# A change to a kernel

A Trainium2 kernel in Tile for eight cores. Each change is traced through the code before it is run; then its result is given, and at the end why.

## The inputs

From the reference program:

~~~python
kernel_name = 'mk_seq_postln_d1_jaxref_r8_8c2ba1'
~~~

The reference program's inputs, by name, type and shape, before any split over the cores:

~~~text
L0_attn_tokens: bfloat16 [8, 512, 128]
L0_attn_norm_w: bfloat16 [128]
L0_attn_Wq: bfloat16 [128, 1024]
L0_attn_Wkv: bfloat16 [128, 2048]
L0_attn_Wo: bfloat16 [1024, 128]
L0_attn_q_gamma: bfloat16 [16, 64]
L0_attn_k_gamma: bfloat16 [16, 64]
L0_ffn_rms_w: bfloat16 [128]
L0_ffn_gate_w: bfloat16 [8, 128]
L0_ffn_W1: bfloat16 [8, 128, 512]
L0_ffn_b1: bfloat16 [8, 512]
L0_ffn_W2: bfloat16 [8, 512, 128]
L0_ffn_b2: bfloat16 [8, 128]
~~~

## The kernel

This version passes the check below.

~~~python
import concourse.bass as bass
from concourse import mybir
from concourse.masks import make_identity
F32 = mybir.dt.float32
F16 = mybir.dt.float16
BF16 = mybir.dt.bfloat16
U32 = mybir.dt.uint32
ALU = mybir.AluOpType
ACTF = mybir.ActivationFunctionType
AX = mybir.AxisListType
ET = mybir.EngineType
H = 16
NP = 8
EE = 6000
SHIFT = -0.75
def input_shard_spec():
    return {"L0_attn_tokens": (("core_a", "core_b", "hbm"), None, None)}
class Node:
    __slots__ = ("eng", "dur", "fn", "deps", "prio", "alloc", "uses", "start", "end", "nb", "row", "w", "lag")
    def __init__(self, eng, dur, fn, deps, prio, alloc, uses, nb):
        self.eng, self.dur, self.fn, self.prio = eng, dur, fn, prio
        self.deps = [d for d in deps if d is not None]
        self.alloc, self.uses, self.nb = alloc, uses, nb
        self.row = False
        self.w = 40
        self.start = self.end = None
class Slot:
    def __init__(self, tag):
        self.tag = tag
        self.users = []
        self.tile = None
class Sched:
    def __init__(self, banks):
        self.banks = banks
        self.nodes = []
    def op(self, eng, dur, fn, deps=(), prio=0, alloc=None, uses=(), nb=0, w=40, lag=0):
        alloc = [] if alloc is None else alloc if isinstance(alloc, list) else [alloc]
        n = Node(eng, dur, fn, list(deps), prio, alloc, list(uses), nb)
        n.w = w
        n.lag = lag
        for s in alloc:
            s.users.append(n)
        for s in uses:
            s.users.append(n)
        self.nodes.append(n)
        return n
    def order(self):
        last = {}
        free = {}
        mode = False
        def pick(n):
            got, tm = [], 0
            for s in n.alloc:
                c = []
                for b in self.banks[s.tag]:
                    if b in got:
                        continue
                    o = last.get(b)
                    if o is None:
                        c.append((0, b))
                    elif all(u.end is not None for u in o.users):
                        c.append((max(u.end for u in o.users) + 110, b))
                if not c:
                    return None
                t, b = min(c)
                got.append(b)
                tm = max(tm, t)
            return tm, got
        pend = list(self.nodes)
        done = []
        while pend:
            best = {}
            for n in pend:
                if any(d.end is None for d in n.deps):
                    continue
                t = n.nb
                for d in n.deps:
                    t = max(t, d.end + n.lag + (60 if d.eng == n.eng else 110))
                if n.alloc:
                    r = pick(n)
                    if r is None:
                        continue
                    t = max(t, r[0])
                t = max(t, free.get(n.eng, 0))
                best.setdefault(n.eng, []).append((t, n))
            assert best, "no runnable node"
            choice = None
            for eng, lst in best.items():
                t0 = min(t for t, _ in lst)
                t, n = min(((t, n) for t, n in lst if t <= t0 + n.w), key=lambda v: v[1].prio)
                if choice is None or t < choice[0]:
                    choice = (t, n)
            t, n = choice
            d = n.dur
            if n.eng == "PE":
                d = d * (2.0 if t < 5600 else 1.0 if t < 8500 else 1.23)
                if n.row != mode:
                    d += 109
                    mode = n.row
            n.start, n.end = t, t + d
            free[n.eng] = n.end
            if n.alloc:
                for s, b in zip(n.alloc, pick(n)[1]):
                    s.bank = b
                    last[b] = s
            pend.remove(n)
            done.append(n)
        done.sort(key=lambda n: n.start)
        return done
BANKS = {
                "s": ["s0", "s1"], "j": ["s1"], "o": ["b4"], "m": ["b5", "b6", "b7"], "t": ["b5", "b6", "b7", "s0"], "u": ["b5", "b6", "b7", "s0", "s1"],
                "tt": ["tt0", "tt1"], "pe": ["pe0", "pe1", "pe2"],
            }
FBANKS = {"m": ["s0", "s1", "b4"]}
def dve(n, r=1):
    return 68 + n / 0.96 / r
def act(n, psum=True):
    return n * 0.833 + (51 if psum else 93)
def kernel(tc, ins, outs):
    nc = tc.nc
    x_d = ins["L0_attn_tokens"]
    out_d = outs[0]
    with (
        tc.sbuf_pool(name="const", bufs=1) as cp,
        tc.sbuf_pool(name="big", bufs=1) as bp,
        tc.psum_pool(name="ps", bufs=1) as ps,
    ):
        sch = Sched(BANKS)
        cur = [sch]
        def op(*args, **kw):
            return cur[0].op(*args, **kw)
        def mt(slot, shape, dt=F32):
            slot.tile = ps.tile(shape, dt, tag=slot.bank, name="m")
            return slot.tile
        cnt = [0]
        def sb(shape, dt, name):
            cnt[0] += 1
            return cp.tile(shape, dt, name=f"{name}_{cnt[0]}")
        x_bf = sb([128, 4, 128], BF16, "x_bf")
        nc.sync.dma_start(out=x_bf[:], in_=x_d[0].rearrange("(p b) d -> p b d", b=4))
        nwc = sb([128, 1], BF16, "nwc")
        nc.scalar.dma_start(out=nwc[:], in_=ins["L0_attn_norm_w"][:, None])
        wqk = sb([128, 2, 1024], BF16, "wqk")
        nc.sync.dma_start(out=wqk[:, 1, 0:384], in_=ins["L0_attn_Wkv"][:, 0:384])
        nc.scalar.dma_start(out=wqk[:, 0, 0:384], in_=ins["L0_attn_Wq"][:, 0:384])
        wv = sb([128, 1024], BF16, "wv")
        nc.sync.dma_start(out=wv[:], in_=ins["L0_attn_Wkv"][:, 1024:2048])
        rows = sb([32, 128], BF16, "rows")
        nc.gpsimd.memset(rows[:], 0.0)
        qg = ins["L0_attn_q_gamma"][:, :].rearrange("(p t) d -> p (t d)", t=2)
        kg = ins["L0_attn_k_gamma"][:, :].rearrange("(p t) d -> p (t d)", t=2)
        nc.sync.dma_start(out=rows[0:8, :], in_=qg)
        nc.sync.dma_start(out=rows[8:16, :], in_=kg)
        nc.sync.dma_start(out=rows[17:18, :], in_=ins["L0_ffn_rms_w"][None, :])
        nc.sync.dma_start(out=wqk[:, 1, 384:1024], in_=ins["L0_attn_Wkv"][:, 384:1024])
        nc.sync.dma_start(out=wqk[:, 0, 384:1024], in_=ins["L0_attn_Wq"][:, 384:1024])
        gwr = sb([8, 128], BF16, "gwr")
        nc.sync.dma_start(out=gwr[:], in_=ins["L0_ffn_gate_w"][:, :])
        rwr = sb([8, 128], BF16, "rwr")
        nc.sync.dma_start(out=rwr[:], in_=ins["L0_ffn_rms_w"][None, :].to_broadcast([8, 128]))
        wo = sb([128, NP, 129], BF16, "wo")
        nc.sync.dma_start(out=wo[:, :, 0:128], in_=ins["L0_attn_Wo"][:, :].rearrange("(p k) d -> k p d", k=128))
        w1 = sb([128, 8, 512], BF16, "w1")
        nc.sync.dma_start(out=w1[:], in_=ins["L0_ffn_W1"][:, :, :].rearrange("e d f -> d e f"))
        w2 = sb([128, 4, 8, 128], BF16, "w2")
        for fc in range(4):
            nc.sync.dma_start(
                out=w2[:, fc], in_=ins["L0_ffn_W2"][:, fc * 128 : (fc + 1) * 128, :].rearrange("e p d -> p e d")
            )
        b1 = sb([8, 512], BF16, "b1")
        nc.sync.dma_start(out=b1[:], in_=ins["L0_ffn_b1"][:, :])
        b2 = sb([8, 128], BF16, "b2")
        nc.sync.dma_start(out=b2[:], in_=ins["L0_ffn_b2"][:, :])
        junk = sb([128, 512], BF16, "junk")
        nc.vector.memset(junk[:], 0.0)
        idf = sb([128, 128], F32, "idf")
        make_identity(nc, idf[:])
        idh = sb([128, 128], F16, "idh")
        idb = sb([128, 128], BF16, "idb")
        bones = sb([128, 2], BF16, "bones")
        eps5 = sb([128, 1], F32, "eps5")
        nc.vector.memset(eps5[:], 1e-5)
        ones = sb([128, 1], F32, "ones")
        nc.vector.memset(ones[:], 1.0)
        nhalf = sb([128, 16], F32, "nhalf")
        nc.vector.memset(nhalf[:], -0.5)
        shift = sb([128, 1], F32, "shift")
        nc.vector.memset(shift[:], SHIFT)
        iota8 = sb([128, 8], F32, "iota8")
        nc.gpsimd.iota(iota8[:], pattern=[[1, 8]], base=0, channel_multiplier=0, allow_small_or_imprecise_dtypes=True)
        nc.vector.memset(bones[:], 0.0)
        nc.vector.memset(bones[0:64, 0:1], 1.0)
        nc.vector.memset(bones[64:128, 1:2], 1.0)
        vaug = sb([128, 4, H, 65], F16, "vaug")
        nc.gpsimd.memset(vaug[:, :, :, 64:65], 1.0)
        qn_all = sb([128, NP, 512], F16, "qn_all")
        kn_all = sb([128, NP, 512], F16, "kn_all")
        qn = [qn_all[:, p] for p in range(NP)]
        kn = [kn_all[:, p] for p in range(NP)]
        a_sb = sb([128, NP, 4, 128], F16, "a")
        aT = sb([128, 4, NP, 128], F16, "aT")
        y_out = sb([128, 4, 128], BF16, "y_out")
        nwf = sb([128, 1], F32, "nwf")
        xhi = sb([128, 512], BF16, "xhi")
        xlo = sb([128, 512], BF16, "xlo")
        ms = sb([128, 4], F32, "ms")
        mse = sb([128, 4], F32, "mse")
        g4 = sb([128, 4], F32, "g4")
        rx = sb([128, 4], F32, "rx")
        cols = sb([128, 32], F32, "cols")
        gk1 = sb([128, 8], F32, "gk1")
        G = sb([128, 8], F32, "G")
        gw = sb([128, 8], F32, "gw")
        rw = cols[:, 17:18]
        xc = sb([128, 4, 128], F32, "xc")
        nmx = sb([128, 4], F32, "nmx")
        nmx2 = sb([128, 4], F32, "nmx2")
        wom = sb([128, NP], F32, "wom")
        steps = [((p,), 0, 2) for p in range(NP)]
        steps += [((p, p + 1), ib0, 1) for ib0 in (2, 3) for p in range(0, NP, 2)]
        T0 = 11500
        tau = []
        t = T0
        for ps_, ib0, nib in steps:
            tau.append(t)
            t += 4000 if nib == 2 else 3700
        tau.append(t)
        sqj = sb([128, 1], F32, "sqj")
        op("ACT", 1300, lambda: nc.scalar.activation(sqj[:], shift[:], ACTF.Sqrt, bias=1.0, scale=0.0), prio=-10)
        warm = Slot("m")
        def f_warm():
            pj = mt(warm, [128, 512])
            for i in range(7):
                nc.tensor.matmul(pj[:], junk[:, 0:128], junk[:], start=True, stop=True)
        n_warm = op("PE", 1350, f_warm, alloc=warm, prio=-10)
        n_idb = op("DVE", dve(128, 2), lambda: nc.vector.tensor_copy(idb[:], idf[:]), prio=-10, nb=1200)
        n_nwf = op("DVE", 70, lambda: nc.vector.tensor_copy(nwf[:], nwc[:]), prio=-9, nb=3400)
        sx = Slot("m")
        def f_xt():
            pxt = mt(sx, [128, 512], BF16)
            for b in range(4):
                nc.tensor.transpose(pxt[:, b * 128 : (b + 1) * 128], x_bf[:, b], idb[:])
        n_xt = op("PE", 300, f_xt, [n_idb], alloc=sx, prio=-9, nb=3400)
        n_hi = op(
            "DVE", dve(512), lambda: nc.vector.tensor_scalar(xhi[:], sx.tile[:], nwf[:], None, ALU.mult),
            [n_xt, n_nwf], uses=[sx], prio=-8,
        )
        n_lo = op(
            "DVE", dve(512),
            lambda: nc.vector.scalar_tensor_tensor(xlo[:], sx.tile[:], nwf[:], xhi[:], ALU.mult, ALU.subtract),
            [n_hi], uses=[sx], prio=-8,
        )
        xsqj = sb([128, 128], F32, "xsqj")
        def f_ms():
            for b in range(4):
                nc.scalar.activation(xsqj[:], x_bf[:, b], ACTF.Square, accum_out=ms[:, b : b + 1])
        n_ms = op("ACT", 4 * 293, f_ms, prio=-8, nb=3000)
        n_mse = op(
            "DVE", 75,
            lambda: nc.vector.tensor_scalar(mse[:], ms[:], 1.0 / 128.0, 1.1920928955078125e-07, ALU.mult, ALU.add),
            [n_ms], prio=-7,
        )
        n_g4 = op("DVE", 75, lambda: nc.vector.tensor_scalar(g4[:], mse[:], 1e-24, None, ALU.mult), [n_mse], prio=-7)
        n_rx = op(
            "POOL", 950, lambda: nc.gpsimd.tensor_tensor(rx[:], mse[:], nhalf[:, 0:4], ALU.pow), [n_mse], prio=-7
        )
        n_idh = op("DVE", dve(128, 2), lambda: nc.vector.tensor_copy(idh[:], idf[:]), prio=12000, nb=1200)
        sc_ = Slot("m")
        def f_cols():
            pc = mt(sc_, [128, 32], BF16)
            nc.tensor.transpose(pc[:], rows[:], idb[0:32, 0:32])
        n_pc = op("PE", 60, f_cols, [n_idb], alloc=sc_, prio=-5, nb=6300)
        n_cols = op("DVE", 100, lambda: nc.vector.tensor_copy(cols[:], sc_.tile[:]), [n_pc], uses=[sc_], prio=-5)
        n_gk = op(
            "DVE", 80,
            lambda: nc.vector.tensor_scalar(gk1[:], cols[:, 8:16], 1.0, 64.0 / 50.0, ALU.add, ALU.mult),
            [n_cols], prio=-4,
        )
        n_G = op(
            "DVE", 80,
            lambda: nc.vector.scalar_tensor_tensor(G[:], cols[:, 0:8], 1.0, gk1[:], ALU.add, ALU.mult),
            [n_gk], prio=-4,
        )
        raws = [[sb([128, 512], F32, "raw") for _ in range(2)] for _ in range(4)]
        sqs = [[sb([128, 512], BF16, "sq") for _ in range(2)] for _ in range(4)]
        hls = [sb([128, 128], BF16, "hl") for _ in range(2)]
        hlTs = [sb([128, 128], BF16, "hlT") for _ in range(2)]
        for hl_ in hls:
            nc.vector.memset(hl_[:], 0.0)
        sel = sb([128, 8, 128], BF16, "sel")
        n_sel = op(
            "POOL", 2300,
            lambda: nc.gpsimd.tensor_tensor(
                sel[:].rearrange("r t (h d) -> r (t h) d", h=2),
                idb[:, 0:16].unsqueeze(2).to_broadcast([128, 16, 64]),
                idb[:, 16:32].unsqueeze(2).to_broadcast([128, 16, 64]),
                ALU.add,
            ),
            [n_idb], prio=-8,
        )
        n_kn = [None] * NP
        n_qn = [None] * NP
        n_qn0 = [None] * NP
        tab = [None]
        def projection(p):
            base = tau[p] - 13000 if p > 1 else -1000 + 500 * p
            cw = 500 if p == 0 else 300 if p == 1 else 150
            mtag = "u" if p < 2 else "m"
            raw = raws[p % 4]
            sq = sqs[p % 4]
            war = [n_kn[p - 4], n_qn[p - 4]] if p >= 4 else []
            rs = sb([128, 2, 4, 2], F32, "rs")
            gs = sb([128, 2, 4, 2], F32, "gs")
            hl = hls[p % 2]
            hlT = hlTs[p % 2]
            n_raw = [None, None]
            n_sq = [None, None]
            for tt_ in (1, 0):
                s = Slot(mtag)
                def f(tt_=tt_, s=s):
                    pp = mt(s, [128, 512])
                    w = wqk[:, tt_, p * 128 : (p + 1) * 128]
                    nc.tensor.matmul(pp[:], w, xhi[:], start=True, stop=False)
                    nc.tensor.matmul(pp[:], w, xlo[:], start=False, stop=True)
                n = op("PE", 430, f, [n_hi, n_lo] + war, w=cw, prio=base + 10 - (EE if p > 1 else 0), alloc=s, nb=4500 if p < 3 else 8000)
                if p <= 2:
                    n_sq[tt_] = op(
                        "ACT", act(512),
                        lambda tt_=tt_, s=s: nc.scalar.activation(sq[tt_][:], s.tile[:], ACTF.Square),
                        [n], w=cw, prio=base + 20 - (EE if p > 1 else 0), uses=[s],
                    )
                n_raw[tt_] = op(
                    "DVE", dve(512), lambda tt_=tt_, s=s: nc.vector.tensor_copy(raw[tt_][:], s.tile[:]),
                    [n], w=cw, prio=base + 30 - (EE if p > 1 else 0), uses=[s],
                )
                if p > 2:
                    if tt_ == 1:
                        n_sq[tt_] = op(
                            "POOL", 1110,
                            lambda tt_=tt_: nc.gpsimd.tensor_tensor(sq[tt_][:], raw[tt_][:], raw[tt_][:], ALU.mult),
                            [n_raw[tt_]], w=cw, prio=base + 40 - (EE if p > 1 else 0),
                        )
                    else:
                        n_sq[tt_] = op(
                            "ACT", act(512),
                            lambda tt_=tt_, s=s: nc.scalar.activation(sq[tt_][:], s.tile[:], ACTF.Square),
                            [n], w=cw, prio=base + 50 - (EE if p > 1 else 0), uses=[s],
                        )
            s2 = Slot(mtag)
            gsq = g4[:].unsqueeze(2).to_broadcast([128, 4, 2])
            parts = [(1,), (0,)] if p == 1 else [(1, 0)]
            n4s = []
            for part in parts:
                t0, t1 = min(part), max(part) + 1
                def f2(part=part):
                    if part == parts[0]:
                        mt(s2, [128, 2, 4, 2])
                    for tt_ in part:
                        for b in range(4):
                            nc.tensor.matmul(
                                s2.tile[:, tt_, b, :], sq[tt_][:, b * 128 : (b + 1) * 128], bones[:],
                                start=True, stop=True,
                            )
                first = part == parts[0]
                n2 = op(
                    "PE", 225 * len(part), f2, [n_sq[t_] for t_ in part], w=cw, prio=base + 60 - (EE if p > 1 else 0),
                    alloc=s2 if first else None, uses=[] if first else [s2],
                )
                n3 = op(
                    "DVE", 90,
                    lambda t0=t0, t1=t1: nc.vector.tensor_tensor(
                        gs[:, t0:t1], s2.tile[:, t0:t1], gsq.unsqueeze(1).to_broadcast([128, t1 - t0, 4, 2]), ALU.max
                    ),
                    [n2, n_g4], w=cw, prio=base + 70, uses=[s2],
                )
                if p == 0:
                    n4 = op("ACT", 110, lambda: nc.scalar.activation(gs[:], gs[:], ACTF.Sqrt), [n3], w=cw, prio=base + 80)
                    tab[0] = op(
                        "ACT", 1300, lambda: nc.scalar.activation(sqj[:], shift[:], ACTF.Tanh), [n4], w=cw, prio=base + 90
                    )
                    n4 = op("DVE", 210, lambda: nc.vector.reciprocal(rs[:], gs[:]), [n4], w=cw, prio=base + 100)
                else:
                    n4 = op(
                        "POOL", 300 + 166 * 8 * len(part),
                        lambda t0=t0, t1=t1: nc.gpsimd.tensor_tensor(
                            rs[:, t0:t1].rearrange("p t b h -> p (t b h)"),
                            gs[:, t0:t1].rearrange("p t b h -> p (t b h)"),
                            nhalf[:, 0 : 8 * (t1 - t0)], ALU.pow,
                        ),
                        [n3], w=cw, prio=base + 110,
                    )
                n4s.append(n4)
            rsf = rs[:].rearrange("p t b h -> p (t b h)")
            n5 = op("DVE", 85, lambda: nc.vector.tensor_copy(hl[:, 0:16], rsf), n4s, w=cw, prio=base + 120)
            n6 = op(
                "DVE", 85, lambda: nc.vector.tensor_tensor(hl[:, 16:32], rsf, hl[:, 0:16], ALU.subtract), [n5],
                w=cw, prio=base + 130,
            )
            sh_ = Slot(mtag)
            n7 = op(
                "PE", 60, lambda: nc.tensor.transpose(mt(sh_, [128, 128], BF16)[:], hl[:], idb[:]), [n6],
                w=cw, prio=base + 140, alloc=sh_,
            )
            n6 = op(
                "DVE", 135, lambda: nc.vector.tensor_copy(hlT[:], sh_.tile[:]), [n7, n_sel], w=cw, prio=base + 150, uses=[sh_]
            )
            for tt_ in (1, 0):
                s = Slot(mtag)
                def fb(tt_=tt_, s=s):
                    pb = mt(s, [128, 512])
                    for b in range(4):
                        nc.tensor.matmul(
                            pb[:, b * 128 : (b + 1) * 128], sel[:, tt_ * 4 + b], hlT[:], start=True, stop=True
                        )
                nb_ = op("PE", 220, fb, [n6], w=cw, prio=base + 160, alloc=s)
                if tt_ == 1:
                    n_kn[p] = op(
                        "DVE", dve(512),
                        lambda s=s: nc.vector.tensor_tensor(kn[p], raw[1][:], s.tile[:], ALU.mult),
                        [nb_, n_raw[1]], w=cw, prio=base + 170, uses=[s],
                    )
                else:
                    hs = [(0, 512)] if p > 0 else [(0, 256), (256, 512)]
                    for a, b_ in hs:
                        nq = op(
                            "DVE", dve(b_ - a),
                            lambda s=s, a=a, b_=b_: nc.vector.scalar_tensor_tensor(
                                qn[p][:, a:b_], raw[0][:, a:b_], G[:, p : p + 1], s.tile[:, a:b_], ALU.mult, ALU.mult
                            ),
                            [nb_, n_raw[0], n_G], w=cw, prio=base + 180, uses=[s],
                        )
                        if a == 0:
                            n_qn0[p] = nq
                    n_qn[p] = nq
        n_v = {}
        def vproj(b, hf, eng, prio):
            s = Slot("u" if hf == 0 and b < 2 else "m")
            def f():
                pv = mt(s, [128, 512])
                w = wv[:, hf * 512 : (hf + 1) * 512]
                nc.tensor.matmul(pv[:], xhi[:, b * 128 : (b + 1) * 128], w, start=True, stop=False)
                nc.tensor.matmul(pv[:], xlo[:, b * 128 : (b + 1) * 128], w, start=False, stop=True)
            n = op("PE", 430, f, [n_hi, n_lo], prio=prio, alloc=s, nb=5000)
            def g():
                dst = vaug[:, b, hf * 8 : hf * 8 + 8, 0:64]
                src = s.tile[:].rearrange("p (h d) -> p h d", d=64)
                if eng == "ACT":
                    nc.scalar.activation(dst, src, ACTF.Copy, scale=rx[:, b : b + 1])
                else:
                    nc.vector.tensor_scalar(dst, src, rx[:, b : b + 1], None, ALU.mult)
            n_v[b, hf] = op(
                eng, act(512) + 93 if eng == "ACT" else dve(512), g, [n, n_rx], prio=prio + 100, uses=[s]
            )
        for p in range(NP):
            projection(p)
        for b in range(4):
            vproj(b, 0, "ACT", (5000 if b < 2 else 9000) + b * 100)
        for b in range(4):
            vproj(b, 1, "DVE", tau[1] + b * 2500)
        def f_x1():
            for b in range(4):
                nc.scalar.activation(xsqj[:], x_bf[:, b], ACTF.Copy, accum_out=nmx[:, b : b + 1])
        n_x1 = op("ACT", 4 * 293, f_x1, [n_ms], prio=3000)
        n_x2 = op(
            "DVE", 75, lambda: nc.vector.tensor_scalar(nmx2[:], nmx[:], 1.0 / 128.0, None, ALU.mult), [n_x1],
            prio=tau[4],
        )
        n_xc = op(
            "POOL", 1200,
            lambda: nc.gpsimd.tensor_tensor(
                xc[:], x_bf[:], nmx2[:].unsqueeze(2).to_broadcast([128, 4, 128]), ALU.subtract
            ),
            [n_x2], prio=tau[6],
        )
        wsum = sb([128, NP, 64], F32, "wsum")
        def f_wom():
            nc.gpsimd.tensor_tensor(wsum[:], wo[:, :, 0:64], wo[:, :, 64:128], ALU.add)
            k = 32
            while k > 1:
                nc.gpsimd.tensor_tensor(wsum[:, :, 0:k], wsum[:, :, 0:k], wsum[:, :, k : 2 * k], ALU.add)
                k //= 2
            nc.gpsimd.tensor_tensor(wom[:], wsum[:, :, 0], wsum[:, :, 1], ALU.add)
        n_w1 = op("POOL", 3200, f_wom, prio=45000, nb=46000)
        n_wo = op(
            "DVE", 75,
            lambda: nc.vector.tensor_scalar(wo[:, :, 128], wom[:], 1.0 / 128.0, None, ALU.mult),
            [n_w1], prio=tau[8],
        )
        gwf = sb([8, 128], F32, "gwf")
        gst = sb([8, 6], F32, "gst")
        gmv = sb([8, 2], F32, "gmv")
        gwc = sb([8, 128], F32, "gwc")
        n_g1 = op("POOL", 400, lambda: nc.gpsimd.tensor_tensor(gwf[:], gwr[:], rwr[:], ALU.mult), prio=tau[5], nb=14000)
        n_g2 = op("DVE", 210, lambda: nc.vector.bn_stats(gst[:], gwf[:]), [n_g1], prio=tau[5])
        n_g2 = op("DVE", 130, lambda: nc.vector.bn_aggr(gmv[:], gst[:]), [n_g2], prio=tau[5])
        n_g3 = op(
            "DVE", 150,
            lambda: nc.vector.tensor_scalar(gwc[:], gwf[:], gmv[:, 0:1], None, ALU.subtract), [n_g2], prio=tau[5],
        )
        sg = Slot("m")
        n_g4t = op(
            "PE", 60, lambda: nc.tensor.transpose(mt(sg, [128, 8])[:], gwc[:], idf[0:8, 0:8]), [n_g3], prio=tau[5],
            alloc=sg,
        )
        n_gw = op("DVE", 80, lambda: nc.vector.tensor_copy(gw[:], sg.tile[:]), [n_g4t], uses=[sg], prio=tau[5])
        rec_all = sb([128, 4, NP, 2], F32, "rec_all")
        n_recs = []
        n_at = {}
        last_s = []
        for i, (prs, ib0, nib) in enumerate(steps):
            ni = nib * 128
            q0 = ib0 * 128
            stt = Slot("tt")
            spe = Slot("pe")
            s_sl = [Slot("s"), Slot("s")]
            def f_s(s_sl=s_sl, nib=nib, ni=ni, q0=q0, prs=prs):
                for s in s_sl:
                    mt(s, [128, 1024])
                for k, p in enumerate(prs):
                    for jb in range(4):
                        for h in range(2):
                            pr = slice(h * 64, (h + 1) * 64)
                            dst = s_sl[h].tile[:] if nib == 2 else s_sl[k].tile[:, h * 512 : (h + 1) * 512]
                            nc.tensor.matmul(
                                dst[:, jb * ni : (jb + 1) * ni],
                                kn[p][pr, jb * 128 : (jb + 1) * 128],
                                qn[p][pr, q0 : q0 + ni],
                                start=True, stop=True,
                            )
            def f_t(k, s_sl=s_sl, stt=stt):
                if k == 0:
                    stt.tile = bp.tile([128, 2, 1024], F32, tag=stt.bank, name="tt")
                nc.scalar.activation(stt.tile[:, k], s_sl[k].tile[:], ACTF.Tanh)
            deps = [n_kn[p] for p in prs] + [n_qn0[p] if ib0 == 0 else n_qn[p] for p in prs]
            if i >= NP:
                deps.append(last_s[NP - 1 if i < 12 else 11])
            n_s = op("PE", 430, f_s, deps, prio=0, alloc=s_sl, w=400)
            n_s.row = True
            n_t = []
            for k in range(2):
                n_t.append(
                    op(
                        "ACT", act(1024), lambda k=k, f_t=f_t: f_t(k),
                        [n_s, tab[0]] + n_t, prio=tau[i] + k, alloc=stt if k == 0 else None,
                        uses=[s_sl[k]] + ([stt] if k else []),
                    )
                )
            last_s.append(n_s)
            def f_e(stt=stt, spe=spe):
                spe.tile = bp.tile([128, 2, 1024], F16, tag=spe.bank, name="pe")
                nc.scalar.activation(spe.tile[:], stt.tile[:], ACTF.Exp, scale=6.25)
            n_ex = op("ACT", act(2048, False), f_e, n_t, prio=tau[i] + 5, alloc=spe, uses=[stt])
            for k, p in enumerate(prs):
                so = Slot("o")
                nj = 0
                def f_pv(so=so, spe=spe, nib=nib, ni=ni, p=p, k=k, nj=nj):
                    mt(so, [128, nib, 2, 65])
                    for _ in range(nj):
                        nc.tensor.matmul(
                            so.tile[:, 0].rearrange("q h d -> q (h d)"), junk[:, 0:128], junk[:, 0:130],
                            start=True, stop=True,
                        )
                    for ib in range(nib):
                        for h in range(2):
                            src = spe.tile[:, h] if nib == 2 else spe.tile[:, k, h * 512 : (h + 1) * 512]
                            for jb in range(4):
                                nc.tensor.matmul(
                                    so.tile[:, ib, h, :],
                                    src[:, jb * ni + ib * 128 : jb * ni + (ib + 1) * 128],
                                    vaug[:, jb, 2 * p + h, :],
                                    start=(jb == 0), stop=(jb == 3),
                                )
                n_pv = op(
                    "PE", 215 * nib + 54 * nj, f_pv, [n_ex] + [n_v[b, p // 4] for b in range(4)], prio=0,
                    alloc=so, uses=[spe],
                )
                rec = rec_all[:, ib0 : ib0 + nib, p]
                n_rec = op(
                    "DVE", 85 + 17 * nib,
                    lambda so=so, rec=rec: nc.vector.reciprocal(rec, so.tile[:, :, :, 64]),
                    [n_pv], prio=0, uses=[so],
                )
                n_recs.append(n_rec)
                n_nm = op(
                    "DVE", dve(128 * nib),
                    lambda so=so, rec=rec, p=p, ib0=ib0, nib=nib: nc.vector.tensor_tensor(
                        a_sb[:, p, ib0 : ib0 + nib].rearrange("q b (h d) -> q b h d", h=2),
                        so.tile[:, :, :, 0:64],
                        rec.unsqueeze(3).to_broadcast([128, nib, 2, 64]),
                        ALU.mult,
                    ),
                    [n_rec], prio=0, uses=[so],
                )
                if ib0 < 3:
                    n_dt = op(
                        "SP", 1200,
                        lambda ib0=ib0, nib=nib, p=p: nc.sync.dma_start_transpose(
                            aT[:, ib0 : ib0 + nib, p], a_sb[:, p, ib0 : ib0 + nib].rearrange("q b d -> q (b d)")
                        ),
                        [n_nm], prio=0,
                    )
                    n_dt = op("DMA", 1, lambda: None, [n_dt], lag=1500)
                    for b in range(nib):
                        n_at[p, ib0 + b] = n_dt
                    continue
                sa = Slot("m")
                def f_at(sa=sa, nib=nib, ib0=ib0, p=p):
                    pt = mt(sa, [128, nib, 128], F16)
                    for ib in range(nib):
                        nc.tensor.transpose(pt[:, ib], a_sb[:, p, ib0 + ib], idh[:])
                n_tr = op("PE", 55 * nib, f_at, [n_nm, n_idh], prio=tau[i] + 3500, alloc=sa)
                n_at_ = op(
                    "DVE", dve(128 * nib, 2),
                    lambda sa=sa, ib0=ib0, nib=nib, p=p: nc.vector.tensor_copy(aT[:, ib0 : ib0 + nib, p], sa.tile[:]),
                    [n_tr], prio=tau[i] + 3600, uses=[sa],
                )
                for b in range(nib):
                    n_at[p, ib0 + b] = n_at_
        def warm_pe(dep, k):
            sj = Slot("j")
            def f():
                pj = mt(sj, [128, 512])
                for _ in range(k):
                    nc.tensor.matmul(pj[:, 0:256], junk[:, 0:128], junk[:, 0:256], start=True, stop=True)
            op("PE", 107 * k, f, [dep], prio=1e9, alloc=sj)
        ptiles = {}
        sh_t = {}
        split = [None]
        y_done = []
        def post(ib, ib0, base, span, redo=None):
            k_ = [0]
            if redo is None:
                aT_b, xc_b, y_b, n_first = aT[:, ib], xc[:, ib], y_out[:, ib], [n_wo, n_xc, n_gw]
                n_first += [n_at[p, ib0] for p in range(NP)]
            else:
                (aT_b, xc_b, y_b), n_first = redo, []
            def psb(shape, dt, name):
                if (name, ib) not in ptiles:
                    ptiles[name, ib] = sb(shape, dt, name)
                return ptiles[name, ib]
            mtag = "t" if ib == 3 and ib0 is not None else "m"
            lead = [False]
            def P(step=None):
                k_[0] += 1
                return (45000 if lead[0] else base) + span * k_[0] / 40.0
            sw = Slot(mtag)
            def f():
                pw = mt(sw, [128, 512])
                for p in range(NP):
                    nc.tensor.matmul(pw[:, 0:129], aT_b[:, p], wo[:, p], start=(p == 0), stop=(p == NP - 1))
            n = op("PE", 8 * 57, f, n_first, prio=P(), alloc=sw)
            zc = psb([128, 128], F32, "zc")
            mcol = psb([128, 1], F32, "mcol")
            n = op("DVE", 75, lambda: nc.vector.tensor_copy(mcol[:], sw.tile[:, 128:129]), [n], prio=P(), uses=[sw])
            n_zc = op(
                "DVE", 263,
                lambda: nc.vector.scalar_tensor_tensor(
                    zc[:], sw.tile[:, 0:128], mcol[:], xc_b, ALU.subtract, ALU.add
                ),
                [n], prio=P(), uses=[sw],
            )
            def stay_warm(n, slot, k, c0):
                if ib or ib0 is None:
                    return
                def f():
                    for _ in range(k):
                        nc.tensor.matmul(slot.tile[:, c0:512], junk[:, 0:128], junk[:, c0:512], start=True, stop=True)
                op("PE", 213 * k * (512 - c0) / 512, f, [n], prio=1e9, uses=[slot])
            stay_warm(n, sw, 2, 256)
            keep_warm = ib == 3 and ib0 is not None
            if keep_warm:
                warm_pe(n_at[NP - 1, ib0], 2)
                warm_pe(n, 2)
                warm_pe(n_zc, 3)
            sz = Slot(mtag)
            n_pz = op(
                "PE", 180, lambda: nc.tensor.transpose(mt(sz, [128, 512])[:, 0:128], zc[:], idf[:]), [n_zc], prio=P(), alloc=sz
            )
            stay_warm(n_pz, sz, 3, 256)
            st6 = psb([128, 6], F32, "st6")
            n = op("DVE", dve(128), lambda: nc.vector.bn_stats(st6[:], zc[:]), [n_zc], prio=P())
            mv = psb([128, 2], F32, "mv")
            n = op("DVE", 100, lambda: nc.vector.bn_aggr(mv[:], st6[:]), [n], prio=P())
            zT = psb([128, 128], F32, "zT")
            n_zT = op("DVE", dve(128), lambda: nc.vector.tensor_copy(zT[:], sz.tile[:, 0:128]), [n_pz], prio=P(), uses=[sz])
            pin = psb([128, 2], F32, "pin")
            n1 = op("DVE", 72, lambda: nc.vector.tensor_scalar(pin[:, 0:1], mv[:, 1:2], 1e-5, None, ALU.add), [n], prio=P())
            n2 = op(
                "DVE", 72,
                lambda: nc.vector.tensor_scalar(pin[:, 1:2], mv[:, 1:2], 1.0 + 1e-6, 1e-11, ALU.mult, ALU.add),
                [n], prio=P(),
            )
            rst = psb([128, 2], F32, "rst")
            n_rst = op(
                "POOL", 664, lambda: nc.gpsimd.tensor_tensor(rst[:], pin[:], nhalf[:, 0:2], ALU.pow), [n1, n2], prio=P()
            )
            sl = Slot(mtag)
            n_pl = op(
                "PE", 200,
                lambda: nc.tensor.matmul(mt(sl, [128, 512])[:, 0:8], zT[:], gw[:], start=True, stop=True),
                [n_zT], prio=P(), alloc=sl,
            )
            stay_warm(n_pl, sl, 4, 256)
            lg = psb([128, 8], F32, "lg")
            n_lg = op("DVE", 76, lambda: nc.vector.tensor_copy(lg[:], sl.tile[:, 0:8]), [n_pl], prio=P(), uses=[sl])
            xw = psb([128, 128], BF16, "xw")
            n_xw = op("DVE", dve(128, 2), lambda: nc.vector.tensor_scalar(xw[:], zT[:], rw, None, ALU.mult), [n_zT], prio=P())
            mx = psb([128, 8], F32, "mx")
            n_mx = op("DVE", 80, lambda: nc.vector.max(mx[:], lg[:]), [n_lg], prio=P())
            ix = psb([128, 8], U32, "ix")
            n_ix = op("DVE", 80, lambda: nc.vector.max_index(ix[:], mx[:], lg[:]), [n_mx], prio=P())
            mk = psb([128, 8], BF16, "mk")
            n_mk = op(
                "DVE", 133, lambda: nc.vector.tensor_scalar(mk[:], iota8[:], ix[:, 0:1], None, ALU.is_equal), [n_ix], prio=P()
            )
            mks = psb([128, 8], BF16, "mks")
            n_mks = op(
                "DVE", 133, lambda: nc.vector.tensor_scalar(mks[:], mk[:], rst[:, 1:2], None, ALU.mult), [n_mk, n_rst], prio=P()
            )
            nm = psb([128, 1], F32, "nm")
            n_nm = op(
                "DVE", 72,
                lambda: nc.vector.tensor_scalar(nm[:], mx[:, 0:1], rst[:, 1:2], -1.0, ALU.mult, ALU.mult),
                [n_mx, n_rst], prio=P(),
            )
            if keep_warm:
                warm_pe(n_zT, 3)
                warm_pe(n_lg, 2)
                warm_pe(n_ix, 2)
                warm_pe(n_mk, 2)
                warm_pe(n_mks, 2)
            lead[0] = False
            xm = psb([128, 8, 128], BF16, "xm")
            n_xm = []
            for g in range(2):
                s = Slot(mtag)
                def f(g=g, s=s):
                    pb = mt(s, [128, 4, 128])
                    for k in range(4):
                        e = g * 4 + k
                        nc.tensor.matmul(
                            pb[:, k], mks[:, e : e + 1].to_broadcast([128, 128]), idb[:], start=True, stop=True
                        )
                n = op("PE", 230, f, [n_mks], prio=P(), alloc=s)
                n_xm.append(
                    op(
                        "DVE", dve(512),
                        lambda g=g, s=s: nc.vector.tensor_tensor(
                            xm[:, g * 4 : (g + 1) * 4], s.tile[:], xw[:].unsqueeze(1).to_broadcast([128, 4, 128]), ALU.mult
                        ),
                        [n, n_xw], prio=P(), uses=[s],
                    )
                )
            spm = Slot(mtag)
            n = op(
                "PE", 60, lambda: nc.tensor.transpose(mt(spm, [8, 128], BF16)[:], mk[:], idb[:]), [n_mk], prio=P(), alloc=spm
            )
            mT = psb([8, 128], BF16, "mT")
            n_mT = op("DVE", dve(128, 2), lambda: nc.vector.tensor_copy(mT[:], spm.tile[:]), [n], prio=P(), uses=[spm])
            ex = psb([128, 8], F32, "ex")
            se = psb([128, 1], F32, "se")
            n_ex = op(
                "ACT", 380,
                lambda: nc.scalar.activation(ex[:], lg[:], ACTF.Exp, bias=nm[:], scale=rst[:, 1:2], accum_out=se[:]),
                [n_nm, n_lg], prio=P(), lag=0 if ib == 3 else 1500,
            )
            sh = Slot(mtag)
            n_h = None
            ob = P()
            for e in range(8):
                def f(e=e):
                    if e == 0 and redo is None:
                        sh_t[ib] = mt(sh, [128, 4, 128])
                    if e == 0:
                        sh.tile = sh_t[ib]
                    for fc in range(4):
                        nc.tensor.matmul(
                            sh.tile[:, fc], w1[:, e, fc * 128 : (fc + 1) * 128], xm[:, e],
                            start=(e == 0 and fc == 0), stop=False, skip_group_check=True,
                        )
                n_h = op(
                    "PE", 225, f, [n_xm[e // 4], n_h], prio=P(), alloc=sh if e == 0 else None, uses=[sh] if e else []
                )
            def f():
                for fc in range(4):
                    nc.tensor.matmul(
                        sh.tile[:, fc], b1[:, fc * 128 : (fc + 1) * 128], mT[:],
                        start=False, stop=(fc == 3), skip_group_check=True,
                    )
            n_h = op("PE", 225, f, [n_h, n_mT], prio=P(), uses=[sh])
            sbb = Slot(mtag)
            n_bb = op(
                "PE", 60, lambda: nc.tensor.matmul(mt(sbb, [128, 128])[:], mT[:], b2[:], start=True, stop=True),
                [n_mT], prio=P(), alloc=sbb,
            )
            sc = psb([128, 1], F32, "sc")
            n_sc = op("DVE", 76, lambda: nc.vector.reciprocal(sc[:], se[:]), [n_ex], prio=P())
            scm = psb([128, 8], F32, "scm")
            n_scm = op(
                "DVE", 76, lambda: nc.vector.tensor_scalar(scm[:], mk[:], sc[:], 0.5, ALU.mult, ALU.mult), [n_sc, n_mk], prio=P()
            )
            x1 = psb([128, 128], F32, "x1")
            n_x1_ = op(
                "DVE", dve(128, 2), lambda: nc.vector.tensor_scalar(x1[:], zc[:], rst[:, 0:1], None, ALU.mult),
                [n_rst, n_zc], prio=P(),
            )
            yb = psb([128, 128], F32, "yb")
            n_y = op(
                "DVE", 263,
                lambda: nc.vector.scalar_tensor_tensor(yb[:], sbb.tile[:], sc[:], x1[:], ALU.mult, ALU.add),
                [n_bb, n_x1_, n_sc], prio=P(), uses=[sbb],
            )
            if redo is None and ib == 3:
                split[0] = op("PE", 1, lambda: None, [n_h, n_y, n_scm] + y_done, prio=-1)
                n_h = split[0]
            th = psb([128, 4, 128], F32, "th")
            g2 = psb([128, 4, 128], BF16, "g2")
            n_g = []
            for q in range(2):
                sl_ = slice(q * 2, q * 2 + 2)
                n = op(
                    "ACT", act(256), lambda sl_=sl_: nc.scalar.activation(th[:, sl_], sh.tile[:, sl_], ACTF.Tanh, scale=0.5),
                    [n_h], prio=P(), uses=[sh], lag=0 if ib == 3 else 600,
                )
                n_g.append(
                    op(
                        "DVE", dve(256),
                        lambda sl_=sl_: nc.vector.scalar_tensor_tensor(
                            g2[:, sl_], th[:, sl_], 1.0, sh.tile[:, sl_], ALU.add, ALU.mult
                        ),
                        [n], prio=P(), uses=[sh],
                    )
                )
            if keep_warm:
                warm_pe(n_h, 8)
                op("ACT", 1300, lambda: nc.scalar.activation(sqj[:], shift[:], ACTF.Sqrt, bias=1.0, scale=0.0), [n], prio=P())
            ycur = yb
            yns = [psb([128, 128], F32, f"yn{k}") for k in range(2)]
            for g in range(4):
                s = Slot("t" if ib == 2 else mtag)
                def f(g=g, s=s):
                    py = mt(s, [128, 2, 128])
                    for fc in range(4):
                        nc.tensor.matmul(
                            py[:].rearrange("p e d -> p (e d)"), g2[:, fc],
                            w2[:, fc, g * 2 : g * 2 + 2].rearrange("p e d -> p (e d)"),
                            start=(fc == 0), stop=(fc == 3),
                        )
                n = op("PE", 440, f, n_g, prio=P(), alloc=s)
                for k in range(2):
                    if ib == 3 and k == 1:
                        if g == 0:
                            n_y2 = op(
                                "DVE", 202,
                                lambda s=s: nc.vector.tensor_scalar(yns[1][:], s.tile[:, 1], scm[:, 1:2], None, ALU.mult),
                                [n, n_scm], prio=P(), uses=[s],
                            )
                        else:
                            n_y2 = op(
                                "DVE", 263,
                                lambda s=s, e=g * 2 + 1: nc.vector.scalar_tensor_tensor(
                                    yns[1][:], s.tile[:, 1], scm[:, e : e + 1], yns[1][:], ALU.mult, ALU.add
                                ),
                                [n, n_y2, n_scm], prio=P(), uses=[s],
                            )
                        continue
                    ynew = yns[0 if ib == 3 else k]
                    n_y = op(
                        "DVE", 263,
                        lambda s=s, k=k, e=g * 2 + k, a=ynew, b=ycur: nc.vector.scalar_tensor_tensor(
                            a[:], s.tile[:, k], scm[:, e : e + 1], b[:], ALU.mult, ALU.add
                        ),
                        [n, n_y, n_scm], prio=P(), uses=[s],
                    )
                    ycur = ynew
            if ib == 3:
                n_y = op(
                    "DVE", 200, lambda: nc.vector.tensor_tensor(yns[0][:], yns[0][:], yns[1][:], ALU.add),
                    [n_y, n_y2], prio=P(),
                )
            st7 = psb([128, 6], F32, "st7")
            n = op("DVE", dve(128), lambda: nc.vector.bn_stats(st7[:], ycur[:]), [n_y], prio=P())
            mv2 = psb([128, 2], F32, "mv2")
            n = op("DVE", 100, lambda: nc.vector.bn_aggr(mv2[:], st7[:]), [n], prio=P())
            if ib == 3 and ib0 is not None:
                std = psb([128, 1], F32, "std")
                n = op(
                    "ACT", 300, lambda: nc.scalar.activation(std[:], mv2[:, 1:2], ACTF.Sqrt, bias=eps5[:]), [n], prio=P()
                )
                rstd = psb([128, 1], F32, "rstd")
                n = op("DVE", 75, lambda: nc.vector.reciprocal(rstd[:], std[:]), [n], prio=P())
                op(
                    "DVE", 256,
                    lambda: nc.vector.tensor_scalar(
                        y_out[:, ib], ycur[:], mv2[:, 0:1], rstd[:], ALU.subtract, ALU.mult
                    ),
                    [n], prio=P(),
                )
                return
            pin2 = psb([128, 1], F32, "pin2")
            n = op("DVE", 72, lambda: nc.vector.tensor_scalar(pin2[:], mv2[:, 1:2], 1e-5, None, ALU.add), [n], prio=P())
            rst2 = psb([128, 1], F32, "rst2")
            n = op("POOL", 450, lambda: nc.gpsimd.tensor_tensor(rst2[:], pin2[:], nhalf[:, 0:1], ALU.pow), [n], prio=P())
            n = op(
                "DVE", 256,
                lambda: nc.vector.tensor_scalar(y_b, ycur[:], mv2[:, 0:1], rst2[:], ALU.subtract, ALU.mult),
                [n], prio=P(),
            )
            y_done.append(n)
        post(0, 0, tau[8], 12000)
        post(1, 1, tau[8] + 3000, 14000)
        post(2, 2, tau[12], 12000)
        post(3, 3, tau[16] - 2000, 1000)
        gath = [cp.tile([128, 8, n * 128], BF16, name=f"gath{i}") for i, n in enumerate((3, 1))]
        def send(ci, ib0, nib):
            src = y_out[:, ib0 : ib0 + nib].rearrange("p b d -> p (b d)")
            dst = gath[ci]
            with tc.collective(replica_groups=[list(range(8))], shared_outs=[dst[:]], sems=1) as cc:
                (recv,) = cc.sems
                cc.remote_dma_broadcast_einops(dst[:], src, remote_sem=recv, repeat="R p f -> S p R f")
                cc.wait_inc(recv, 16, acquire=[dst[:]])
            nc.sync.dma_start(
                out=out_d[:, :, :].rearrange("r (p b) d -> p r b d", b=4)[:, :, ib0 : ib0 + nib, :],
                in_=dst[:].rearrange("p r (b d) -> p r b d", d=128),
            )
        t1 = sb([128, 64], F32, "t1")
        t2 = sb([128, 64], F32, "t2")
        cnt_ = sb([128, 1], F32, "cnt")
        ok_i = sb([1, 1], mybir.dt.int32, "ok_i")
        rf = rec_all[:].rearrange("p a b c -> p (a b c)")
        n = op("DVE", 140, lambda: nc.vector.tensor_scalar(t1[:], rf, 1e-6, None, ALU.is_ge), n_recs, prio=tau[-1])
        n = op(
            "DVE", 140, lambda: nc.vector.scalar_tensor_tensor(t2[:], rf, 4.0, t1[:], ALU.is_le, ALU.mult), [n],
            prio=tau[-1],
        )
        n = op("DVE", 140, lambda: nc.vector.tensor_reduce(cnt_[:], t2[:], AX.X, ALU.add), [n], prio=tau[-1])
        s1 = Slot("m")
        n = op(
            "PE", 60,
            lambda: nc.tensor.matmul(mt(s1, [1, 1])[:], cnt_[:], ones[:], start=True, stop=True), [n],
            prio=tau[-1], alloc=s1,
        )
        n = op("DVE", 80, lambda: nc.vector.tensor_copy(ok_i[:], s1.tile[:]), [n], prio=tau[-1], uses=[s1])
        split[0].deps.append(n)
        def fallback():
            tf = bp.tile([128, 2, 512], F32, tag="tt0", name="tf")
            ef = bp.tile([128, 2, 512], F16, tag="pe0", name="ef")
            eT = bp.tile([128, 2, 4, 128], F16, tag="pe1", name="eT")
            qf = sb([128, 1, 128], F16, "qf")
            kf = sb([128, 1, 512], F16, "kf")
            vf = sb([128, 4, 2, 64], F16, "vf")
            af = sb([128, 128], F16, "af")
            aTf = sb([128, NP, 128], F16, "aTf")
            mrow = sb([128, 2], F32, "mrow")
            nrow = sb([128, 2], F32, "nrow")
            den = sb([128, 2], F32, "den")
            rden = sb([128, 2], F32, "rden")
            with tc.For_i(0, 4, 1) as ib:
                with tc.For_i(0, NP, 1) as p:
                    nc.gpsimd.tensor_copy(qf[:], qn_all[:, bass.ds(p, 1), bass.ds(ib * 128, 128)])
                    nc.gpsimd.tensor_copy(kf[:], kn_all[:, bass.ds(p, 1), :])
                    nc.gpsimd.tensor_copy(vf[:], vaug[:, :, bass.ds(2 * p, 2), 0:64])
                    for h in range(2):
                        pr = slice(h * 64, (h + 1) * 64)
                        sp = ps.tile([128, 512], F32, tag=f"s{h}", name="fs")
                        nc.tensor.matmul(sp[:], qf[pr, 0], kf[pr, 0], start=True, stop=True)
                        nc.scalar.activation(tf[:, h], sp[:], ACTF.Tanh)
                    nc.vector.tensor_reduce(mrow[:], tf[:], AX.X, ALU.max)
                    nc.vector.tensor_scalar(nrow[:], mrow[:], -6.25, None, ALU.mult)
                    for h in range(2):
                        nc.scalar.activation(
                            ef[:, h], tf[:, h], ACTF.Exp, bias=nrow[:, h : h + 1], scale=6.25,
                            accum_out=den[:, h : h + 1],
                        )
                    nc.vector.reciprocal(rden[:], den[:])
                    pt = ps.tile([128, 2, 4, 128], F16, tag="s0", name="fpt")
                    for h in range(2):
                        for jb in range(4):
                            nc.tensor.transpose(pt[:, h, jb], ef[:, h, jb * 128 : (jb + 1) * 128], idh[:])
                    nc.vector.tensor_copy(eT[:], pt[:])
                    po = ps.tile([128, 2, 64], F32, tag="b4", name="fpo")
                    for h in range(2):
                        for jb in range(4):
                            nc.tensor.matmul(po[:, h], eT[:, h, jb], vf[:, jb, h], start=(jb == 0), stop=(jb == 3))
                    nc.vector.tensor_tensor(
                        af[:].rearrange("p (h d) -> p h d", h=2), po[:],
                        rden[:].unsqueeze(2).to_broadcast([128, 2, 64]), ALU.mult,
                    )
                    pa = ps.tile([128, 128], F16, tag="b4", name="fpa")
                    nc.tensor.transpose(pa[:], af[:], idh[:])
                    nc.vector.tensor_copy(aTf[:, bass.ds(p, 1), :], pa[:].unsqueeze(1))
                cur[0] = Sched(FBANKS)
                post(3, None, 0, 900, (aTf, xc[:, bass.ds(ib, 1)].rearrange("p o d -> p (o d)"),
                                       y_out[:, bass.ds(ib, 1)].rearrange("p o d -> p (o d)")))
                for n in cur[0].order():
                    n.fn()
        seq = sch.order()
        cut = seq.index(split[0])
        eng = {ET.PE, ET.Activation, ET.DVE, ET.Pool}
        with tc.manual_schedule(engines=eng):
            for n in seq[:cut]:
                n.fn()
        ok = nc.values_load(ok_i[0:1, 0:1], min_val=0, max_val=64 * 128)
        with tc.If(ok != 64 * 128):
            fallback()
        send(0, 0, 3)
        with tc.manual_schedule(engines=eng):
            for n in seq[cut:]:
                n.fn()
        send(1, 3, 1)
~~~

## The check

Each version is built for the chip and then run in the instruction-level simulator with its race detector on. The run must end, and the outputs must be finite and agree with the reference within bounds. A version can fail by a data race, a semaphore race, a deadlock, NaN or inf, wrong values, a read of memory that it has not written, or a refusal by the build. The simulator fills memory that was never written with NaN and refuses most reads of bytes that still belong to an earlier tile. Tile gives a tile its slot at its first write; tiles of one tag take their slots in the order in which the code first writes them, while other ready work may be reordered; a deadlock over slots is found when the kernel is built.

## Change 1, to the kernel above

~~~diff
--- before.py
+++ after.py
@@ -682,7 +682,13 @@
             mv = psb([128, 2], F32, "mv")
             n = op("DVE", 100, lambda: nc.vector.bn_aggr(mv[:], st6[:]), [n], prio=P())
             zT = psb([128, 128], F32, "zT")
-            n_zT = op("DVE", dve(128), lambda: nc.vector.tensor_copy(zT[:], sz.tile[:, 0:128]), [n_pz], prio=P(), uses=[sz])
+            tail = ib == 3 and ib0 is not None
+            n_zT = op(
+                "ACT" if tail else "DVE", 300 if tail else dve(128),
+                lambda: nc.scalar.activation(zT[:], sz.tile[:, 0:128], ACTF.Copy)
+                if tail else nc.vector.tensor_copy(zT[:], sz.tile[:, 0:128]),
+                [n_pz], prio=P(), uses=[sz],
+            )
             pin = psb([128, 2], F32, "pin")
             n1 = op("DVE", 72, lambda: nc.vector.tensor_scalar(pin[:, 0:1], mv[:, 1:2], 1e-5, None, ALU.add), [n], prio=P())
             n2 = op(
@@ -756,7 +762,12 @@
                 "PE", 60, lambda: nc.tensor.transpose(mt(spm, [8, 128], BF16)[:], mk[:], idb[:]), [n_mk], prio=P(), alloc=spm
             )
             mT = psb([8, 128], BF16, "mT")
-            n_mT = op("DVE", dve(128, 2), lambda: nc.vector.tensor_copy(mT[:], spm.tile[:]), [n], prio=P(), uses=[spm])
+            n_mT = op(
+                "ACT" if tail else "DVE", 300 if tail else dve(128, 2),
+                lambda: nc.scalar.activation(mT[:], spm.tile[:], ACTF.Copy)
+                if tail else nc.vector.tensor_copy(mT[:], spm.tile[:]),
+                [n], prio=P(), uses=[spm],
+            )
             ex = psb([128, 8], F32, "ex")
             se = psb([128, 1], F32, "se")
             n_ex = op(
@@ -764,7 +775,7 @@
                 lambda: nc.scalar.activation(ex[:], lg[:], ACTF.Exp, bias=nm[:], scale=rst[:, 1:2], accum_out=se[:]),
                 [n_nm, n_lg], prio=P(), lag=0 if ib == 3 else 1500,
             )
-            sh = Slot(mtag)
+            sh = Slot("m")
             n_h = None
             ob = P()
             for e in range(8):
@@ -801,7 +812,8 @@
             )
             x1 = psb([128, 128], F32, "x1")
             n_x1_ = op(
-                "DVE", dve(128, 2), lambda: nc.vector.tensor_scalar(x1[:], zc[:], rst[:, 0:1], None, ALU.mult),
+                "POOL", 400,
+                lambda: nc.gpsimd.tensor_tensor(x1[:], zc[:], rst[:, 0:1].to_broadcast([128, 128]), ALU.mult),
                 [n_rst, n_zc], prio=P(),
             )
             yb = psb([128, 128], F32, "yb")
~~~

### Trace

1. Hunks in the diff's order.
- Hunk 1: `tail = ib == 3 and ib0 is not None` is added. For the tail block the copy of `sz.tile[:, 0:128]` into `zT` ([128,128] F32, SBUF) moves from DVE to `nc.scalar.activation(..., ACTF.Copy)`, and its node becomes "ACT" with duration 300.
- Hunk 2: the same move for `mT` ([8,128] BF16), read from `spm.tile` ([8,128] BF16 in PSUM).
- Hunk 3: `sh = Slot(mtag)` becomes `sh = Slot("m")`. For main block 3 the banks become b5, b6, b7 in place of b5, b6, b7, s0.
- Hunk 4: `x1` goes from a DVE `tensor_scalar` to a GpSimd `tensor_tensor` of `zc` with `rst[:, 0:1].to_broadcast([128, 128])`, for every block and for the fallback.

2. Hunk 1, legality and binding. `tail` is a local of `post`, set once per call and before both lambdas. `lambda: A if tail else B` parses as a lambda whose body is the conditional, so exactly one instruction is issued. The calls give `tail` = False for post(0,0), post(1,1), post(2,2), True for post(3,3), and False for `post(3, None, ...)`. The Trainium skill's PSUM page lets ScalarE read PSUM in any dtype at element alignment; here the source is fp32 at offset 0, the output fp32 SBUF. Copy of fp32 with default scale and bias leaves the values alone. Legal.

3. Hunk 1, order. Are the readers of `zT` ordered after the ACT write? They are `nc.tensor.matmul(mt(sl, ...)[:, 0:8], zT[:], gw[:], ...)` with deps `[n_zT]`, and `n_xw` with deps `[n_zT]`. The node variable `n_zT` is unchanged, so emission follows the write, and Tile tracks the access across engines when it generates semaphores. The bank of `sz` has PE as writer, then ACT as its only reader; `stay_warm` returns at once because `ib` is nonzero. The next owner of that bank starts only after `all(u.end is not None for u in o.users)`, and `uses=[sz]` lists the ACT node. Tile orders same-bank accesses within a tensor and the slot's reuse. The warm-up matmuls use Slot("j"), bank s1, which is not in the "t" list, so a concurrent ACT read meets no PE write in its bank. Closed.

4. Hunk 2. `spm` holds a BF16 transpose of 128 columns, unit step, even length, so each element lies at its own address. ACT reads 8 partitions of it and writes BF16 SBUF. Values are a 0/1 mask, exact in bf16. Readers: the `b1` matmuls have deps `[n_h, n_mT]`, the `b2` matmul `[n_mT]`. Does Copy need a table change that could corrupt Exp or Tanh? The Trainium skill's ScalarE page says copy is in every set as filler, and loads are inserted before any activation that needs one. Closed.

5. Hunk 3, main path. Main block 3 opens `sh` at e = 0 through `mt(sh, [128, 4, 128])`, which is 2048 bytes, one bank, and b5..b7 are one-bank tags. It is held across `split[0]` until both Tanh and both `scalar_tensor_tensor` reads finish. Can the Python scheduler run out of banks and hit `assert best`? Suppose sh of blocks 1, 2 and 3 hold b5, b6 and b7. Block 2's second-layer slots are `Slot("t" if ib == 2 else mtag)`, so they may take s0; block 2 finishes, frees its bank, and block 1's "m" slots proceed. Block 3's other slots are "t" and are freed by readers that do not depend on the split: `xm` by DVE, `spm` by ACT, `sbb` by `yb`. By then the score tiles on s0 are done, since block 3's first matmul needs `n_at[p, 3]` for all p. No cycle arises, even in that extreme case. The check slot `s1` on "m" is also brief. After the split, block 3's second-layer slots take "t", that is b5, b6, b7 or s0, and drain in order.

6. Hunk 3, fallback. `if e == 0: sh.tile = sh_t[ib]` makes the fallback write into the main block's `sh` tile. The fallback's own tiles use tags s0, s1 and b4 (`fs`, `fpt`, `fpo`, `fpa`, and `FBANKS = {"m": ["s0", "s1", "b4"]}`). Would a live `sh` block them? It could only if `sh` sat on s0, since it is read after the cut. With "m" it sits on b5, b6 or b7, disjoint from all three tags. The change removes that possibility. In the fallback `mtag` was already "m" because `ib0` is None, so "m" exists in FBANKS. The first matmul there has `start=(e == 0 and fc == 0)`, so it clears the bank's bits for a fresh group. Closed.

7. Other slots across the cut. Do any hold s0 or b4 past it? `split[0]` depends on `[n_h, n_y, n_scm] + y_done` and later on the `ok_i` node. `sbb` ends at `n_y`, before the cut; each `warm_pe` slot has a single node. Only `sh` crosses. Closed.

8. Hunk 4, operands. `x1`, `zc` and `rst` are SBUF F32; GpSimd may not touch PSUM and none of these is there. The broadcast input is [128,1] with step 0 to [128,128], matching out and in0. The passing code gives GpSimd a broadcast input in `n_xc`. All three start at partition 0, and the fp32 product is the same function as before.

9. Hunk 4, order. `rst` is written by GpSimd's pow, `zc` by DVE; deps stay `[n_rst, n_zc]`. `n_rst` to `x1` is now GpSimd after GpSimd. The Trainium skill warns that consecutive Pool instructions are no barrier between cores. Here each core reads its own 16 partitions of `rst`, which it wrote itself, and Tile adds the dependency for the access besides. The reader `n_y` has `[n_bb, n_x1_, n_sc]`. Inside the fallback loop the next trip's x1 write against the previous trip's `yb` read is a WAR pair that the loop's back-edge barrier orders. Shared-port contention with DVE only delays.

10. Order under `manual_schedule`. New durations and engines move start times. Can the per-engine orders now contradict each other? `done.sort(key=lambda n: n.start)` gives one total order; each node starts at least 60 past its deps' ends, or at the reused slot's end plus 110. Every wait therefore points to an earlier emission, so FIFO queues cannot cross. The two halves are cut from that order; every dep of `split[0]` starts earlier. Node "POOL" maps to `ET.Pool` in `eng`. On the fallback Sched, nodes are called in order too, and the three banks allow `sh` plus two transient slots.

11. Space. No new tile is created: `zT`, `mT` and `x1` keep their shapes and `ptiles` keys.

12. Weighing. No fault was found. The riskiest new access is the long-lived `sh` tile on a smaller bank list, read after the fallback. It closes by `FBANKS = {"m": ["s0", "s1", "b4"]}` being disjoint from b5, b6 and b7, and by `"t" if ib == 2` leaving s0 as an outlet for block 2. The remaining doubt is the shifted greedy schedule, which is safe by construction. The forecast is a pass.

Verdict before the run: it passes the check (chance of passing: 90 in 100).

### Result

The version passed the check.

## Why change 1 passed

A near version deadlocked:

~~~text
concourse.bass_interp.DeadlockException: Deadlock detected!
Tile fs_1977 (needed by I-1962, BassTileLoopBlock from kernel.py::969) is waiting for a slot of tag 's0' of pool 'ps' (bufs=1); all of that tag's slots are held by m_1856.
If the tiles on a line above must be live at the same time, raise bufs= for their tag or give some of them another tag.
Core 0, ins I-2014, InstMatmult from kernel.py::650 deadlocked waiting for instruction I-2010, InstTensorCopy from kernel.py::1001 to complete in instruction I-2014
Core 0, ins I-2014, InstMatmult from kernel.py::650 deadlocked waiting for instruction I-2009, InstMatmult from kernel.py::1000 to start in instruction I-2014
[cut]
~~~

From that version to this one:

~~~diff
--- before.py
+++ after.py
@@ -686,5 +686,6 @@
             n_zT = op(
                 "ACT" if tail else "DVE", 300 if tail else dve(128),
-                lambda: (nc.scalar.copy if tail else nc.vector.tensor_copy)(zT[:], sz.tile[:, 0:128]),
+                lambda: nc.scalar.activation(zT[:], sz.tile[:, 0:128], ACTF.Copy)
+                if tail else nc.vector.tensor_copy(zT[:], sz.tile[:, 0:128]),
                 [n_pz], prio=P(), uses=[sz],
             )
@@ -764,5 +765,6 @@
             n_mT = op(
                 "ACT" if tail else "DVE", 300 if tail else dve(128, 2),
-                lambda: (nc.scalar.copy if tail else nc.vector.tensor_copy)(mT[:], spm.tile[:]),
+                lambda: nc.scalar.activation(mT[:], spm.tile[:], ACTF.Copy)
+                if tail else nc.vector.tensor_copy(mT[:], spm.tile[:]),
                 [n], prio=P(), uses=[spm],
             )
@@ -774,5 +776,5 @@
                 [n_nm, n_lg], prio=P(), lag=0 if ib == 3 else 1500,
             )
-            sh = Slot(mtag)
+            sh = Slot("m")
             n_h = None
             ob = P()
~~~

The place most easily broken is the bank of block 3's `sh`. That tile is written before `split[0]` and still read after it by the Tanh activations and the `g2` operations, and `fallback()` stands in between. The fallback takes its own PSUM tiles from tags `s0`, `s1` and `b4`. With `bufs=1`, a main-path tile on one of these that is read again after the cut cannot be released in time.

`sh = Slot("m")` keeps it out: `BANKS` gives "m" only `b5`, `b6`, `b7`. Under `mtag`, which is "t" for main block 3, `s0` was also allowed.

The near version's message shows that case: `fs_1977` waits for tag `s0`, "held by m_1856". The message does not name the slot behind `m_1856`, but the code leaves only block 3's `sh`: every other tile that may sit on `s0` and is written before the cut has its last reader among the ancestors of `split[0]`, and `sh` is the only slot whose banks the fix changes. The rule that a tag's slot must be free comes from the message, the bank lists from the code.

The kernel before the change also had `Slot(mtag)`. No line forbade `s0` there; likely its durations and engines made the greedy `order()` choose another bank. The ACT and POOL moves changed those times. The other two hunks shown only respell the copies into `zT` and `mT`.

On a chip. No chip run of this version is shown, and a pass in the simulator leaves that open.

The trace in hindsight. The forecast was right. Step 6 decided it: it asked whether a live `sh` could block the fallback's tiles and closed it with the disjoint tags. Step 7 adds that no other slot with a bank crosses the cut.

Loose rather than false: step 10, "starts at least 60 past its deps' ends, or at the reused slot's end plus 110". The dependency bound is 60 on one engine and 110 across engines, plus the node's lag in both cases, and a slot's reuse is a further bound taken by max, not an alternative. The emission order still follows.

False: step 5, "No cycle arises, even in that extreme case", and with it "safe by construction" in step 12. The `xm` and `spm` slots of blocks 1 and 2 are also on "m", and their `sh` cannot be finished without them. If the three `sh` tiles took `b5`, `b6` and `b7` before those slots were placed, no bank would come free, because block 3's `sh` waits for `split[0]` and that waits for `y_done`; `assert best` would then fire. The pass shows only that this build's greedy order did not reach that state.

The pass settles step 12's doubt about the shifted schedule for this build. The near version's deadlock confirms the hazard of step 6.

To carry over. When durations or engines change in a list-scheduled Tile kernel whose PSUM tags have one slot each (`bufs=1`), check that every PSUM tile live across a conditional block can only be given tags which that block does not allocate.
